# A change to a kernel

A Trainium2 kernel in raw Bass. Each change is traced through the code before it is run; then its result is given, and at the end why.

## The inputs

From the reference program:

~~~python
kernel_name = 'mk_prb_d1_jaxref_r8_bf320b'
_drawn_inputs = setup_inputs
def setup_inputs(seed: int=0):
    np.random.seed(seed)
    _w = jnp.asarray
    def _L0_attn_setup():
        import jax, jax.numpy as jnp
        import numpy as np
        B, S, D, H = (2, 256, 256, 16)
        HD = D // H
        NEG = jnp.float32(-1000000000.0)
        key = jax.random.key(seed)
        ks = jax.random.split(key, 6)
        slopes = np.array([2 ** (-8.0 * (i + 1) / H) for i in range(H)], dtype=np.float32)
        return {'hidden_states': jax.random.normal(ks[0], (B, S, D), jnp.float32), 'qkv_w': jax.random.normal(ks[1], (3 * D, D), jnp.float32) * (1.0 / np.sqrt(D)), 'qkv_b': jax.random.normal(ks[2], (3 * D,), jnp.float32) * 0.01, 'out_w': jax.random.normal(ks[3], (D, D), jnp.float32) * (1.0 / np.sqrt(D)), 'out_b': jax.random.normal(ks[4], (D,), jnp.float32) * 0.01, 'alibi_slopes': jnp.asarray(slopes)}
    _L0_attn_in = _L0_attn_setup()
    def _L0_ffn_setup():
        import jax, jax.numpy as jnp
        import numpy as np
        B, S, H = (1, 128, 256)
        F = 128
        E = 16
        K = 2
        NS = 1
        ROUTE_SCALE = 1.0
        key = jax.random.key(seed)
        ks = jax.random.split(key, 8)
        def w(k, shape, fan_in):
            return jax.random.normal(k, shape, jnp.float32) * fan_in ** (-0.5)
        return {'hidden_states': jax.random.normal(ks[0], (B, S, H), jnp.float32), 'gate_w': w(ks[1], (H, E), H), 'expert_bias': jnp.zeros((E,), jnp.float32), 'shared_gate_w': w(ks[2], (H, F * NS), H), 'shared_up_w': w(ks[3], (H, F * NS), H), 'shared_down_w': w(ks[4], (F * NS, H), F * NS), 'experts_gate_up': w(ks[5], (E, H, 2 * F), H), 'experts_down': w(ks[6], (E, F, H), F)}
    _L0_ffn_in = _L0_ffn_setup()
    _d = {'L0_attn_hidden_states': _L0_attn_in['hidden_states'], 'L0_attn_qkv_w': _L0_attn_in['qkv_w'], 'L0_attn_qkv_b': _L0_attn_in['qkv_b'], 'L0_attn_out_w': _L0_attn_in['out_w'], 'L0_attn_out_b': _L0_attn_in['out_b'], 'L0_attn_alibi_slopes': _L0_attn_in['alibi_slopes'], 'L0_ffn_gate_w': _L0_ffn_in['gate_w'], 'L0_ffn_expert_bias': _L0_ffn_in['expert_bias'], 'L0_ffn_shared_gate_w': _L0_ffn_in['shared_gate_w'], 'L0_ffn_shared_up_w': _L0_ffn_in['shared_up_w'], 'L0_ffn_shared_down_w': _L0_ffn_in['shared_down_w'], 'L0_ffn_experts_gate_up': _L0_ffn_in['experts_gate_up'], 'L0_ffn_experts_down': _L0_ffn_in['experts_down']}
    _x0 = _d['L0_attn_hidden_states']
    _d['L0_attn_hidden_states'] = jax.random.normal(jax.random.fold_in(jax.random.key(seed), 1), (2, 1024, 256), dtype=_x0.dtype)
    del _x0
    return _d
def setup_inputs(seed=0):
    import zlib
    import numpy as np
    out = dict(_drawn_inputs(seed))
    spreads = {'L0_ffn_expert_bias': (0.0, 0.1)}
    factors = {'L0_attn_qkv_b': 5.958, 'L0_attn_out_b': 7.617}
    for name, (base, spread) in spreads.items():
        noise = np.random.default_rng([zlib.crc32(name.encode()), seed]).standard_normal(out[name].shape)
        drawn = base * np.exp(spread * noise) if base else spread * noise
        out[name] = jnp.asarray(drawn.astype(out[name].dtype))
    for name, factor in factors.items():
        out[name] = (out[name] * factor).astype(out[name].dtype)
    return out
~~~

## The kernel

This version passes the check below. Parts that the changes do not touch are left out, as marked.

~~~python
from contextlib import ExitStack
import numpy as np
import concourse.bass as bass
import concourse.mybir as mybir
F32 = mybir.dt.float32
F32R = mybir.dt.float32r
BF16 = mybir.dt.bfloat16
I32 = mybir.dt.int32
ALU = mybir.AluOpType
ACT = mybir.ActivationFunctionType
AX = mybir.AxisListType
P = 128
B, S, D, H = 2, 1024, 256, 16
HD = D // H
T = B * S
TT = T // P
KC = D // P
E, F, K_TOP = 16, 128, 2
NT = (K_TOP * T + E * (P - 1)) // P + 1
NT = -(-NT // 4) * 4
SLOTS = NT * P
HG = 4
NG = B * H // HG
QT = S // P
CH = 512
NEG = -1.0e30
LN_EPS = 1e-5
Q_PARTS = (0, 0, 0, 1, 1, 2)
K_PARTS = (0, 1, 2, 0, 1, 0)
AUX0 = 6 * HD
N_ALIBI = 12
N0 = AUX0 + N_ALIBI
K_MAX = N0
K_EXP = N0 + 3
N_AUX = K_EXP - AUX0
AUXP = H // 2 * N_AUX
STEPS = [(qc, kb) for qc in range(2) for kb in range(4 * qc + 4)]
NS = len(STEPS)
def max_pieces():
    out = [(0, 0, 4), (1, 0, 2), (1, 2, 2)]
    for qt in range(2, QT):
        out += [(qt, j, 1) for j in range(HG)]
    return out
PIECES = max_pieces()
NP = len(PIECES) + 1
RING = 4
EARLY = 7
def schedule():
    items = [("exp", s, j) for s in range(NS) for j in range(HG)]
    exp_cost = [CH - max(0, STEPS[s][1] * P - STEPS[s][0] * CH) + 230 for _, s, _ in items]
    pieces = []
    for (ahead, ps), (start, end) in WINDOWS:
        cost = [(1 + PIECES[p][0]) * P * PIECES[p][2] + 200 if p < NP - 1 else 100 for p in ps]
        pieces += [(start + (end - start) * sum(cost[:n]) / sum(cost), ahead, p) for n, p in enumerate(ps)]
    pieces.sort()
    out, now = [], 0
    for item, cost in zip(items, exp_cost):
        out.append(item)
        if item[2] == OUT_AFTER:
            out.append(("out", item[1]))
        now += cost / sum(exp_cost)
        while pieces and pieces[0][0] <= now:
            out.append(("max", *pieces.pop(0)[1:]))
    return out + [("max", *x[1:]) for x in pieces]
FIRST_HALF = 11
WINDOWS = [((1, range(EARLY, FIRST_HALF)), (0.0, 0.17)), ((1, range(FIRST_HALF, NP)), (0.17, 0.84)),
           ((2, range(EARLY)), (0.85, 1.0))]
OUT_AFTER = 2
ORDER = schedule()
FINAL = ([("divide", n) for n in range(2 * NG - 2)] + [("project", t) for t in range(QT)]
         + [("divide", n) for n in range(2 * NG - 2, 2 * NG)] + [("project", t) for t in range(QT, B * QT)])
BESIDE = 2 * NG - 2 + QT
def constants():
    bf = mybir.dt.np(BF16)
    k = np.arange(P)
    above = np.where(k[None, :] > k[:, None], NEG, 0.0)
    pos = np.arange(S)
    a, b, one = pos // 8 * 8, pos % 8, np.ones(S)
    tq = np.stack([one, a, one, b] * 3 + [one] * 3)
    tk = np.stack([a, one, b, one] * 3 + [one] * 3)
    coef = np.zeros((N_AUX, 2, 4), np.float32)
    for r in range(N_ALIBI):
        if r % 2 == 0:
            coef[r, 0, r // 4] = 1
            coef[r, 1, 3] = 1
        else:
            coef[r, 0, 3] = 1
            coef[r, 1, r // 4] = -1
    coef[N_ALIBI:, 1, 3] = 1
    e = np.arange(E)
    row = np.concatenate([E - e, (e[None, :] < e[:, None]).ravel(), np.tile(P * e, E), np.repeat(np.arange(NT), E)])
    sel = np.zeros((P, P), np.float32)
    for m in range(P):
        sel[m // 32 * 32 + HD, m] = 1
    perm = np.zeros((P, P), np.float32)
    perm[k, k // (P // 2) * (P // 2) + k % HD * HG + k // HD % HG] = 1
    lower = (k[:, None] < k[None, :]).astype(np.float32)
    return {
        "c_ident": np.eye(P, dtype=np.float32),
        "c_perm": perm,
        "c_bf": np.concatenate([np.eye(P), above, above.T, lower, np.ones((P, P))], 1).astype(bf),
        "c_pos": np.tile(np.concatenate([tq, tk], 1), (H // 2, 1)).astype(bf),
        "c_coef": np.tile(coef.reshape(N_AUX, 8), (H // 2, 1)),
        "c_sel": sel,
        "c_row": row.astype(np.float32),
    }
def build(nc, x, qkv_w, qkv_b, out_w, out_b, slopes, gate_w, ebias, sg_w, su_w, sd_w, e_gu, e_dn,
          c_ident, c_perm, c_bf, c_pos, c_coef, c_sel, c_row, y):
    ctx = ExitStack()
    with ctx:
        def sb(name, shape, dt=F32):
            return ctx.enter_context(nc.sbuf_tensor(name, shape, dt))
        def sem(name):
            return ctx.enter_context(nc.semaphore(name))
        x_sb = sb("x_sb", [P, TT, D])
        wo_t = sb("wo_t", [P, H // HG, D])
        ident = sb("ident", [P, P])
        cbf = sb("cbf", [P, 5 * P], BF16)
        sel = sb("sel", [P, P])
        v_sb = sb("v_sb", [P, NG, QT, HG * HD])
        yg = sb("yg", [P, 4, D])
        mx = sb("mx", [P, 2, HG * QT])
        nr = sb("nr", [HG * QT, 2, 3, P], BF16)
        nrf = sb("nrf", [HG * QT, 2, P])
        slot_i = sb("slot_i", [P, K_TOP, TT], I32)
        eid = sb("eid", [P, NT], I32)
        gates = sb("gates", [P, K_TOP, TT])
        mv_pad = sb("mv_pad", [P, 12])
        vg = sb("vg", [P, 2, QT, HG, 32])
        ps = ctx.enter_context(nc.psum_tensor("ps", [P, 8 * CH], F32))
        with nc.sbuf_tensor("xh", [P, KC, T], F32R) as xh, nc.sbuf_tensor("xl", [P, KC, T], F32R) as xl:
            pass
        qs = sb("qs", [P, 2, HG, S], BF16)
        ks = sb("ks", [P, 2, HG, S], BF16)
        with ExitStack() as early:
            def tmp(name, shape, dt=F32):
                return early.enter_context(nc.sbuf_tensor(name, shape, dt))
            xn = tmp("xn", [P, TT, D])
            with ExitStack() as first:
                parts = first.enter_context(nc.sbuf_tensor("parts", [P, RING, 3, CH], BF16))
                part_r = first.enter_context(nc.sbuf_tensor("part_r", [P, RING, CH], F32))
# ... lines 142 to 180 left out
            with ExitStack() as first:
                te_h = first.enter_context(nc.sbuf_tensor("te_h", [P, 2, F], F32))
                hh = first.enter_context(nc.sbuf_tensor("hh", [P, 2, F], F32))
            with nc.sbuf_tensor("logits_t", [E, T], F32) as logits_t:
                pass
            th = tmp("th", [P, 2, CH])
            hsh = tmp("hsh", [P, 2, CH])
            with ExitStack() as first:
                def now(name, shape, dt=F32):
                    return first.enter_context(nc.sbuf_tensor(name, shape, dt))
                w_nat = now("w_nat", [P, 6, D])
                wo_nat = now("wo_nat", [P, KC, H // HG, HG, 32])
                pos_t = now("pos_t", [AUXP, 2 * S], BF16)
                aux = now("aux", [AUXP, 4, S], BF16)
            w_dn = tmp("w_dn", [P, E, D])
            x_in = tmp("x_in", [P, 4, D])
            xt = tmp("xt", [P, 2, KC, P])
        pt = sb("pt", [P, 2, HG, CH])
        inv = sb("inv", [P, 2, CH])
        ot = sb("ot", [P, NG, S])
        def bank(n, w=CH, m=P):
            return ps[0:m, n * CH:n * CH + w]
        idb = cbf[:, 0:P]
        mask_q = cbf[:, P:2 * P]
        mask_k = cbf[:, 2 * P:3 * P]
        qkd = nc.dram_tensor("qk_parts", [2, 3, NG, HD, HG, S], BF16, kind="Internal").ap()
        auxd = nc.dram_tensor("aux_rows", [2, NG, HG, N_AUX, S], BF16, kind="Internal").ap()
        xsd = nc.dram_tensor("sorted_tokens", [SLOTS, D], F32, kind="Internal").ap()
        ysd = nc.dram_tensor("sorted_outputs", [SLOTS, D], F32, kind="Internal").ap()
        s_x = [sem(f"x_loaded{i}") for i in range(4)]
        s_w = sem("w_loaded")
        s_c = sem("consts_loaded")
        s_wo = sem("wo_loaded")
        s_ws = sem("small_weights_loaded")
        s_wgu = sem("expert_gate_up_loaded")
        s_wdn = sem("expert_down_loaded")
        s_zero = sem("zeroed")
# ... lines 218 to 256 left out
        s_dn = sem("tile_out_ready")
        s_yo = sem("tile_out_evacuated")
        s_ys = [sem(f"tile_out_stored{i}") for i in range(4)]
        s_ga = [sem(f"rows_gathered{i}") for i in range(4)]
        s_gw = sem("rows_weighed")
        s_gad = sem("rows_added")
        s_ld = [[[sem(f"{side}_half{half}_loaded{p}") for p in range(2)] for half in range(2)] for side in "qk"]
        s_first = [[[sem(f"first_{side}_half{half}_loaded{p}") for p in range(2)] for half in range(2)] for side in "qk"]
        s_vg = sem("vg_ready")
        s_mxr = sem("max_scores_ready")
        s_mxf = sem("max_slot_freed")
        s_nstep = sem("neg_step")
        s_n = sem("neg_ready")
        s_nl = [sem(f"neg_loaded{p}") for p in range(2)]
        s_st = sem("scores_ready")
        s_exp = sem("exp_done")
        s_pv = sem("pv_done")
        s_ev = sem("out_evacuated")
        s_fin = sem("final_step_ready")
        s_inv = sem("final_bank_freed")
        s_dv = sem("divided")
        s_y = sem("y_stored")
        block = ctx.enter_context(nc.Block())
        JOBS = ([("w", kc, c) for kc in range(KC) for c in range(3)] + [("o", oc, 0) for oc in range(2)]
                + [("b", 0, 0)] + [("x", n, 0) for n in range(TT // 2)]
                + [("g", n, 0) for n in range(T // CH)] + [("r", 0, 0)]
                + [("qk", fc, tc) for tc in range(2) for fc in range(4)] + [("k", 0, 0)]
                + [("qk", fc, tc) for tc in range(2, 4) for fc in range(4)] + [("v", n, 0) for n in range(TT // 2)])
        at = {kind: next(n for n, j in enumerate(JOBS) if j[0] == kind) for kind in ("x", "g")}
        X0, G0 = at["x"], at["g"]
        QKJ = [n for n, j in enumerate(JOBS) if j[0] == "qk"]
        NJ, NQK = len(JOBS), len(QKJ)
        HI_OF = [sum(j[0] in ("w", "x", "qk") for j in JOBS[:n + 1]) for n in range(NJ)]
        OUT_BANK = 3
        EXP_CREDIT, PV_CREDIT, MX_CREDIT = 3, 2, 2
        DMA = 16
        N_CONST = 10
        LOADS = 4
        SC = HD ** -0.5
        def load(queue, side, g, par, half, loaded):
            dst, order, done = (qs, ks)[side], (Q_PARTS, K_PARTS)[side], loaded[side][half][par]
            cols = slice(half * CH, (half + 1) * CH)
            for t0, n in ((0, 3), (3, 2), (5, 1)):
                p0 = order[t0]
                if side == 0:
                    src = qkd[0, p0:p0 + 1, bass.ds(g, 1), :, :, cols].rearrange("n g d j s -> (g n) d j s")
                    src = src.broadcast_to([n, HD, HG, CH])
                else:
                    src = qkd[1, 0:n, bass.ds(g, 1), :, :, cols].rearrange("n g d j s -> (g n) d j s")
                queue.dma_start(dst[HD * t0:HD * (t0 + n), par, :, cols], src).then_inc(done, DMA)
            rows = (N_ALIBI, N_AUX)[side]
            queue.dma_start(dst[AUX0:AUX0 + rows, par, :, cols],
                         auxd[side, bass.ds(g, 1), :, 0:rows, cols].rearrange("g j r s -> r (g j) s")
                         ).then_inc(done, DMA)
        @block.sync
        def _(sp):
# ... lines 313 to 333 left out
            for i in range(NQK):
                _, fc, tc = JOBS[QKJ[i]]
                side, g0 = fc // 2, tc // 2 * 4 + fc % 2 * 2
                cols = slice(tc % 2 * CH, (tc % 2 + 1) * CH)
                sp.wait_ge(s_res, i + 1)
                sp.dma_start(qkd[side, :, g0:g0 + 2, :, :, cols].rearrange("n g d j s -> (g d j) n s"),
                             parts[:, i % RING, :, :]).then_inc(s_parts[i % RING], DMA)
            for stored in s_parts:
# ... lines 342 to 344 left out
            def load_tile(k, u):
                sp.dma_start(x_in[:, u, :], xsd[bass.ds(k * P, P), :]).then_inc(s_xin[u], DMA)
            def store_tile(k, u):
                sp.wait_ge(s_yo, k + 1)
                sp.dma_start(ysd[bass.ds(k * P, P), :], y_out[:, u, :]).then_inc(s_ys[u], DMA)
            for k in range(4):
                load_tile(k, k)
            def store_neg(g, par):
                sp.wait_ge(s_n, g + 1)
                for r in range(3):
                    sp.dma_start(qs[N0 + r:N0 + r + 1, par, :, :].rearrange("o j (t c) -> o (j t) c", c=P),
                                 nr[:, par, r, :]).then_inc(s_nl[par], DMA)
            def next_tile(k, u):
                sp.wait_ge(s_tx, k - 3)
                load_tile(k, u)
# ... lines 360 to 367 left out
                store_tile(k, k % 4)
            store_neg(0, 0)
            def group(g, par, ahead):
                if ahead >= 2:
                    sp.wait_ge(s_st, g * (HG * NS) + HG * 4)
                    load(sp, 0, g + 2, par, 0, s_ld)
                    sp.wait_ge(s_st, g * (HG * NS) + HG * 8)
                    load(sp, 1, g + 2, par, 0, s_ld)
                if ahead >= 1:
                    store_neg(g + 1, 1 - par)
                if ahead >= 2:
                    sp.wait_ge(s_st, g * (HG * NS) + HG * NS)
                    load(sp, 0, g + 2, par, 1, s_ld)
                    load(sp, 1, g + 2, par, 1, s_ld)
            with sp.Fori(0, NG // 2 - 1) as i:
                group(i * 2, 0, 2)
                group(i * 2 + 1, 1, 2)
            group(NG - 2, 0, 1)
            yv = y.rearrange("b (t p) d -> p (b t) d", p=P)
            for t in range(TT):
                sp.wait_ge(s_inv, FINAL.index(("project", t)) + 1)
                sp.dma_start(yv[:, t, :], x_sb[:, t, :]).then_inc(s_y, DMA)
            sp.wait_ge(s_y, DMA * TT)
        @block.gpsimd
        def _(pool):
            g_ = nc.gpsimd
            step = [0]
            def link(ins):
                ins.then_inc(s_pool, 1)
                step[0] += 1
                pool.wait_ge(s_pool, step[0])
            g_.memset(y_out[:, :, :], 0.0).then_inc(s_zero, 1)
            g_.memset(wo_nat[:, :, :, :, :], 0.0).then_inc(s_zero, 1)
            g_.memset(eps_t[:, :], LN_EPS).then_inc(s_zero, 1)
            g_.memset(mv_pad[:, 0:1], 0.0).then_inc(s_pv, PV_CREDIT)
            g_.memset(mv_pad[:, 1:2], 0.0).then_inc(s_ev, 1)
            for n in range(8):
                g_.memset(mv_pad[:, 3 + n:4 + n], 0.0).then_inc(s_ld[n // 4][n // 2 % 2][n % 2], LOADS * DMA)
            link(g_.memset(vg[:, :, :, :, :], 0.0))
            link(g_.memset(vg[:, :, :, :, HD:HD + 1], 1.0))
            pool.wait_ge(s_c, DMA * N_CONST)
            g_.tensor_copy(qkb_row[:, :].rearrange("p (g d j) -> p g j d", j=HG, d=HD),
                           qkb_in[:, :].rearrange("p (g j d) -> p g j d", j=HG, d=HD)).then_inc(s_bias, 1)
            link(g_.tensor_copy(sl[:, 0, :], slope_in[:, :]))
            link(g_.tensor_tensor(slr[:, 1, :], slope_in[:, :], sl[:, 0, :], ALU.subtract))
# ... lines 413 to 415 left out
            for side in range(2):
                c = coef_t[:, 4 * side:4 * side + 4]
                link(g_.tensor_scalar(cq[:, side, :], sl[:, 0, :], c[:, 0:1], c[:, 3:4], ALU.mult, ALU.add))
                for k in (1, 2):
                    link(g_.tensor_scalar(slr[:, 0, :], sl[:, k, :], c[:, k:k + 1], None, ALU.mult))
                    link(g_.tensor_tensor(cq[:, side, :], cq[:, side, :], slr[:, 0, :], ALU.add))
            pool.wait_ge(s_slot, 1)
            pool.wait_ge(s_clear, NT // 4 * DMA)
            for t in range(TT):
                for k in range(K_TOP):
                    g_.indirect_dma_start(out=xsd, out_offset=bass.IndirectOffsetOnAxis(ap=slot_i[:, k, t:t + 1], axis=0),
                                          in_=xn[:, t, :], in_offset=None).then_inc(s_scat, DMA)
            def copy_v(g, par):
                g_.tensor_copy(vg[:, par, :, :, 0:HD],
                               v_sb[:, bass.ds(g, 1), :, :].rearrange("p g t (j d) -> p (g t) j d", d=HD)
                               ).then_inc(s_vg, 1)
            pool.wait_ge(s_free, NJ)
            copy_v(0, 0)
            copy_v(1, 1)
            pool.wait_ge(s_sh, TT // 2)
            for stored in s_parts:
                pool.wait_ge(stored, DMA * NQK // RING)
            for g in range(2):
                for half in range(2):
                    load(pool, 0, g, g, half, s_first)
                    load(pool, 1, g, g, half, s_first)
            for u in range(4):
                pool.wait_ge(s_ys[u], NT // 4 * DMA)
            pool.wait_ge(s_sha, TT // 2)
            def copy_next(i, par):
                pool.wait_ge(s_pv, PV_CREDIT + i * (2 * NS) + NS * (par + 1))
                copy_v(i * 2 + par + 2, par)
            def gather(n):
                t, k = n // K_TOP, n % K_TOP
                g_.indirect_dma_start(out=yg[:, n % 4, :], out_offset=None, in_=ysd,
                                      in_offset=bass.IndirectOffsetOnAxis(ap=slot_i[:, k, t:t + 1], axis=0)
                                      ).then_inc(s_ga[n % 4], DMA)
            for n in range(3):
                gather(n)
            for n in range(K_TOP * TT):
                if n == K_TOP * TT // 2:
                    copy_next(0, 0)
                if n + 3 < K_TOP * TT:
                    if n >= 1:
                        pool.wait_ge(s_gad, n)
                    gather(n + 3)
                t, k = n // K_TOP, n % K_TOP
                pool.wait_ge(s_ga[n % 4], DMA * (n // 4 + 1))
                g_.tensor_scalar(yg[:, n % 4, :], yg[:, n % 4, :], gates[:, k, t:t + 1], None, ALU.mult
                                 ).then_inc(s_gw, 1)
                pool.wait_ge(s_gw, n + 1)
                if n >= 1:
                    pool.wait_ge(s_gad, n)
                g_.tensor_tensor(x_sb[:, t, :], x_sb[:, t, :], yg[:, n % 4, :], ALU.add).then_inc(s_gad, 1)
            copy_next(0, 1)
            with pool.Fori(1, NG // 2 - 1) as i:
                for par in range(2):
                    copy_next(i, par)
        @block.scalar
        def _(act):
            sc = nc.scalar
            act.dma_start(ident[:, :], c_ident).then_inc(s_id, DMA)
            act.dma_start(perm[:, :], c_perm).then_inc(s_id, DMA)
            for dst, src in ((cbf, c_bf), (pos_t, c_pos), (coef_t, c_coef), (sel, c_sel)):
                act.dma_start(dst[:, :], src).then_inc(s_c, DMA)
            for half in range(2):
                heads = slopes[half * H // 2:(half + 1) * H // 2].rearrange("(h o) -> h o", o=1)
                act.dma_start(slope_in[:, half:half + 1], heads.unsqueeze(1).broadcast_to([H // 2, N_AUX, 1])
                              ).then_inc(s_c, DMA)
            act.dma_start(qkb_in[:, :], qkv_b[0:2 * D].rearrange("(c p) -> c p", p=P)).then_inc(s_c, DMA)
            act.dma_start(vb[:, :], qkv_b[2 * D:3 * D].partition_broadcast(P)).then_inc(s_c, DMA)
            act.dma_start(row[:, :], c_row.partition_broadcast(P)).then_inc(s_c, DMA)
            act.dma_start(eb[:, :], ebias.partition_broadcast(P)).then_inc(s_c, DMA)
            act.wait_ge(s_zero, 2)
            for oc in range(KC):
                act.dma_start(wo_nat[:, oc, :, :, 0:HD].rearrange("p g j d -> p (g j) d"),
                              out_w[oc * P:(oc + 1) * P, :].rearrange("p (h d) -> p h d", d=HD)).then_inc(s_wo, DMA)
            act.dma_start(wo_nat[:, :, 0, 0, HD:HD + 1].rearrange("p c o -> p (c o)"),
                          out_b.rearrange("(c p) -> p c", p=P), allow_slow_non_contiguous=True).then_inc(s_wo, DMA)
            act.dma_start(gw[:, :, :], gate_w.rearrange("(c p) e -> p c e", p=P)).then_inc(s_ws, DMA)
# ... lines 496 to 498 left out
            def high(n):
                kind, a, b = JOBS[n]
                src = bank(n % 8)
                if kind in ("w", "x", "qk", "r"):
                    act.wait_ge(s_job, n + 1)
# ... lines 504 to 512 left out
                elif kind == "qk":
                    i = QKJ.index(n)
                    if i == 0:
                        act.wait_ge(s_qkb, 2)
# ... lines 517 to 521 left out
            def middle(i):
                act.wait_ge(s_free, QKJ[i] + 1)
                sc.activation(parts[:, i % RING, 1, :], part_r[:, i % RING, :], ACT.Copy).then_inc(s_mid, 1)
# ... lines 525 to 537 left out
            for c in range(4):
                act.wait_ge(s_g1, c + 1)
                if c >= 2:
                    act.wait_ge(s_h, c - 1)
                sc.activation(th[:, c % 2, :], bank(2 * c), ACT.Tanh, scale=0.5).then_inc(s_th, 1)
            def evacuate_x(k, v):
                act.wait_ge(s_tx, k + 1)
                sc.activation(xt[:, v, :, :], bank(v, KC * P).rearrange("p (c n) -> p c n", c=KC), ACT.Copy
                              ).then_inc(s_xt, 1)
            def tile_tanh(k, v):
                act.wait_ge(s_gu, k + 1)
                sc.activation(te_h[:, v, :], bank(2 + v, F), ACT.Tanh, scale=0.5).then_inc(s_tt, 1)
            def tile_step(k, u, left):
                v = u % 2
                act.wait_ge(s_tht, k + 1)
                sc.activation(ht[:, v, :], bank(4 + v, P), ACT.Copy).then_inc(s_ht, 1)
                if left > 2:
                    tile_tanh(k + 2, v)
                if left > 3:
                    evacuate_x(k + 3, 1 - v)
# ... lines 558 to 568 left out
            def exps(g, s, par):
                qc, kb = STEPS[s]
                lo = max(0, kb * P - qc * CH)
                for j in range(HG):
                    n = HG * s + j
                    act.wait_ge(s_st, g * (HG * NS) + n + 1)
                    if j == 0:
                        act.wait_ge(s_pv, g * NS + s + 1)
                    sc.activation(pt[:, s % 2, j, lo:CH], bank(n % 3)[:, lo:CH], ACT.Exp).then_inc(s_exp, 1)
            def evacuate(g, qc):
                act.wait_ge(s_pv, PV_CREDIT + g * NS + (4 if qc == 0 else NS))
                sc.activation(ot[:, bass.ds(g, 1), qc * CH:(qc + 1) * CH].rearrange("p g s -> p (g s)"),
                              bank(OUT_BANK), ACT.Copy).then_inc(s_ev, 1)
            def pair(g):
                for s in range(2 * NS):
                    par, st = s // NS, s % NS
                    exps(g + par, st, par)
                    if st == 4:
                        evacuate(g + par, 0)
                    if s == NS:
                        evacuate(g, 1)
                evacuate(g + 1, 1)
# ... lines 591 to 594 left out
        def _(dve):
# ... lines 596 to 604 left out
            def last_part(i):
                dve.wait_ge(s_mid, i + 1)
                v.tensor_tensor(parts[:, i % RING, 2, :], part_r[:, i % RING, :], parts[:, i % RING, 1, :],
                                ALU.subtract).then_inc(s_res, 1)
            def low(n):
# ... lines 610 to 612 left out
                if kind == "w":
                    dve.wait_ge(s_hi, HI_OF[n])
                    v.scalar_tensor_tensor(wl[:, a, b * D:(b + 1) * D], src[:, 0:D], SC if b == 0 else 1.0,
                                           wh[:, a, b * D:(b + 1) * D], ALU.mult, ALU.subtract).then_inc(s_free, 1)
                elif kind == "o":
                    v.tensor_copy(wo_t[:, :, a * P:(a + 1) * P],
                                  src.rearrange("p (g n) -> p g n", n=P)).then_inc(s_free, 1)
                elif kind == "b":
                    v.tensor_scalar(qkb[:, 0:2], src[:, 0:2], SC, None, ALU.mult).then_inc(s_qkb, 1)
                    v.tensor_copy(qkb[:, 2:4], src[:, 2:4]).then_inc(s_qkb, 1)
                    dve.wait_ge(s_qkb, 2)
# ... lines 624 to 652 left out
            def then(ins):
                ins.then_inc(s_r, 1)
                steps[0] += 1
                dve.wait_ge(s_r, steps[0])
            def over_e(ap):
                return ap.unsqueeze(2).broadcast_to([P, TT, E])
            def over_t(ap):
                return ap.unsqueeze(1).broadcast_to([P, TT, E])
# ... lines 661 to 687 left out
            def place():
# ... lines 689 to 705 left out
                then(v.reduce_sum(eid_f[:, :], et, axis=AX.X))
                v.tensor_scalar(eid[:, :], eid_f[:, :], float(E - 1), None, ALU.min).then_inc(s_free, 1)
            for n in range(X0):
                low(n)
            dve.wait_ge(s_std, 1)
            v.reciprocal(rstd[:, :], std[:, :]).then_inc(s_ln, 1)
            dve.wait_ge(s_ln, 2 * TT + 1)
            for t in range(TT):
                v.tensor_scalar(xn[:, t, :], x_sb[:, t, :], mv[:, t, 0:1], rstd[:, t:t + 1],
                                ALU.subtract, ALU.mult).then_inc(s_xn, 1)
            for n in range(X0, G0):
                low(n)
# ... lines 718 to 721 left out
            for n in range(4):
                side, half = n // 2, n % 2
                v.tensor_scalar(aux[:, n, :], pos_t[:, side * S:(side + 1) * S], cq[:, side, half:half + 1], None,
                                ALU.mult).then_inc(s_aux, 1)
            for n in range(G0, NJ):
                low(n)
# ... lines 728 to 738 left out
            for n in range(TT // 2):
                dve.wait_ge(s_sh, n + 1)
                xs = x_sb[:, 2 * n:2 * n + 2, :].rearrange("p t d -> p (t d)")
                v.tensor_tensor(xs, xs, bank(n), ALU.add).then_inc(s_sha, 1)
            def tile_hidden(k, w):
                dve.wait_ge(s_tt, k + 1)
                v.scalar_tensor_tensor(te_h[:, w, :], te_h[:, w, :], 1.0, bank(2 + w, F), ALU.add, ALU.mult
                                       ).then_inc(s_tstep, 1)
                dve.wait_ge(s_tstep, k + 1)
                v.scalar_tensor_tensor(hh[:, w, :], te_h[:, w, :], 0.5, ps[:, (2 + w) * CH + F:(2 + w) * CH + 2 * F],
                                       ALU.mult, ALU.mult).then_inc(s_hh, 1)
            def tile_step(k, u, left, stored):
                dve.wait_ge(s_dn, k + 1)
                if stored is not None:
                    dve.wait_ge(s_ys[u], stored)
                v.tensor_copy(y_out[:, u, :], bank(6 + u % 2, D)).then_inc(s_yo, 1)
                if left > 2:
                    tile_hidden(k + 2, u % 2)
            for k in range(2):
                tile_hidden(k, k)
            for u in range(4):
                tile_step(u, u, 4, None)
            with dve.Fori(1, NT // 4 - 1) as i:
                for u in range(4):
# ... lines 763 to 765 left out
            def maxima(g, par, p):
                n = g * NP + p
                qt, j0, nj = PIECES[p]
                w = (qt + 1) * P
                dve.wait_ge(s_mxr, n + 1)
                src = ps[:, (4 + 2 * (p % 2)) * CH:(4 + 2 * (p % 2)) * CH + nj * w].rearrange("p (j w) -> p j w", j=nj)
                dst = mx[:, par, :].rearrange("p (j t) -> p j t", j=HG)[:, j0:j0 + nj, qt]
                last = v.reduce_max(dst, src, axis=AX.X)
                last.then_inc(s_mxf, 1)
            def negate(g, par):
                dve.wait_ge(s_mxr, (g + 1) * NP)
                src = bank(6, P, HG * QT)
                v.tensor_scalar(nr[:, par, 0, :], src, -1.0, None, ALU.mult).then_inc(s_nstep, 1)
                dve.wait_ge(s_nstep, g * 2 + 1)
                v.scalar_tensor_tensor(nrf[:, par, :], src, -1.0, nr[:, par, 0, :], ALU.mult,
                                       ALU.subtract).then_inc(s_mxf, 1)
                dve.wait_ge(s_mxf, MX_CREDIT + (g + 1) * NP)
                v.tensor_copy(nr[:, par, 1, :], nrf[:, par, :]).then_inc(s_nstep, 1)
                dve.wait_ge(s_nstep, g * 2 + 2)
                v.tensor_tensor(nr[:, par, 2, :], nrf[:, par, :], nr[:, par, 1, :], ALU.subtract).then_inc(s_n, 1)
            def beside(g, par, ahead):
                for dg, p in [x[1:] for x in ORDER if x[0] == "max"]:
                    if dg > ahead:
                        continue
                    q = (par + dg) % 2
                    if p == NP - 1:
                        negate(g + dg, q)
                    else:
                        maxima(g + dg, q, p)
            for p in range(NP - 1):
                maxima(0, 0, p)
            negate(0, 0)
            for p in range(EARLY):
                maxima(1, 1, p)
            with dve.Fori(0, NG // 2 - 1) as i:
                for par in range(2):
                    beside(i * 2 + par, par, 2)
            beside(NG - 2, 0, 1)
            dve.wait_ge(s_gad, K_TOP * TT)
            for m, (kind, n) in enumerate(FINAL):
                dve.wait_ge(s_fin, m + 1)
                if kind == "divide":
                    v.reciprocal(inv[:, n % 2, :], bank(4 + m % 4)).then_inc(s_inv, 1)
                    dve.wait_ge(s_inv, m + 1)
                    o = ot[:, n // 2, n % 2 * CH:(n % 2 + 1) * CH]
                    v.tensor_tensor(o, o, inv[:, n % 2, :], ALU.mult).then_inc(s_dv, 1)
                else:
                    v.tensor_tensor(x_sb[:, n, :], x_sb[:, n, :], bank(4 + m % 4, D), ALU.add).then_inc(s_inv, 1)
        @block.tensor
        def _(pe):
            te = nc.tensor
            def split_product(out, sides, first=True, last=True):
                ops = [(l, r) for (ah, al, bh, bl) in sides for l, r in ((al, bh), (ah, bl), (ah, bh))]
                for k, (l, r) in enumerate(ops):
                    ins = te.matmul(out, l, r, start=k == 0, stop=k == len(ops) - 1)
                return ins
            pe.wait_ge(s_id, 2 * DMA)
            for n, (kind, a, b) in enumerate(JOBS):
                out = bank(n % 8)
                if n >= 8:
                    pe.wait_ge(s_free, n - 7)
                if kind == "w":
                    pe.wait_ge(s_w, DMA)
                    for k in range(2):
                        ins = te.matmul(out[:, k * P:(k + 1) * P], w_nat[:, 2 * b + k, a * P:(a + 1) * P],
                                        (perm, perm, ident)[b][:, :], start=True, stop=True)
                elif kind == "o":
                    pe.wait_ge(s_wo, 3 * DMA)
                    for hg in range(H // HG):
                        ins = te.transpose(out[:, hg * P:(hg + 1) * P],
                                           wo_nat[:, a, hg, :, :].rearrange("p j d -> p (j d)"), ident[:, :])
                elif kind == "b":
                    pe.wait_ge(s_bias, 1)
                    ins = te.transpose(out[:, 0:4], qkb_row[:, :], ident[0:4, 0:4])
                elif kind == "x":
                    pe.wait_ge(s_xn, 2 * a + 2)
                    for k in range(4):
                        ins = te.transpose(out[:, k * P:(k + 1) * P],
                                           xn[:, 2 * a + k // 2, k % 2 * P:(k % 2 + 1) * P], ident[:, :])
                elif kind == "g":
# ... lines 846 to 851 left out
                    for k, (l, r) in enumerate(ops):
                        ins = te.matmul(out[0:E, :], l, r, start=k == 0, stop=k == len(ops) - 1)
                elif kind == "r":
                    pe.wait_ge(s_free, n)
                    for t in range(TT):
                        ins = te.transpose(out[:, t * E:(t + 1) * E], logits_t[:, t * P:(t + 1) * P],
                                           ident[0:E, 0:E])
                elif kind == "k":
                    pe.wait_ge(s_c, DMA * N_CONST)
                    pe.wait_ge(s_picked, 1)
                    for t in range(TT):
                        te.matmul(out[:, TT * E:TT * E + E], cbf[:, 4 * P:5 * P], picked[:, t, :],
                                  start=t == 0, stop=t == TT - 1)
                    te.matmul(out[:, 0:TT * E], cbf[:, 3 * P:4 * P], picked[:, :, :].rearrange("p t e -> p (t e)"),
# ... lines 866 to 880 left out
            def shared_down(c):
                pe.wait_ge(s_h, c + 1)
                for t in range(4):
                    ins = te.matmul(ps[:, 2 * c * CH + t * D:2 * c * CH + (t + 1) * D],
                                    hsh[:, c % 2, t * P:(t + 1) * P], wsd[:, :], start=True, stop=True)
                    if t % 2:
                        ins.then_inc(s_sh, 1)
# ... lines 888 to 897 left out
            def tile_in(k, u, need):
                pe.wait_ge(s_xin[u], need)
                for c in range(KC):
                    ins = te.transpose(ps[:, (u % 2) * CH + c * P:(u % 2) * CH + (c + 1) * P],
                                       x_in[:, u, c * P:(c + 1) * P], ident[:, :])
                ins.then_inc(s_tx, 1)
            def expert_of(k):
                return pe.value_load(eid[0:1, bass.ds(k, 1)], min_val=0, max_val=E - 1)
            def gate_up(k, w):
                e = expert_of(k)
                pe.wait_ge(s_xt, k + 1)
                for c in range(KC):
                    ins = te.matmul(bank(2 + w, 2 * F), xt[:, w, c, :],
                                    w_gu[:, bass.ds(e, 1), c, :].rearrange("p o f -> p (o f)"),
                                    start=c == 0, stop=c == KC - 1)
                ins.then_inc(s_gu, 1)
            def tile_step(k, u, left, need):
                w = u % 2
                pe.wait_ge(s_hh, k + 1)
                te.transpose(bank(4 + w, P), hh[:, w, :], ident[:, :]).then_inc(s_tht, 1)
                if left > 2:
                    gate_up(k + 2, w)
                if left > 3:
                    tile_in(k + 3, (u + 3) % 4, need)
                e = expert_of(k)
                pe.wait_ge(s_ht, k + 1)
                te.matmul(bank(6 + w, D), ht[:, w, :], w_dn[:, bass.ds(e, 1), :].rearrange("p o f -> p (o f)"),
                          start=True, stop=True).then_inc(s_dn, 1)
# ... lines 926 to 939 left out
            def max_scores(g, par, p):
                pe.wait_ge(s_mxf, g * NP + p + 1)
                base = (4 + 2 * (p % 2)) * CH
                if p == NP - 1:
                    pe.wait_ge(s_mxf, MX_CREDIT + g * NP + NP - 1)
                    te.transpose(bank(6, P, HG * QT), mx[:, par, :], ident[:, :]).then_inc(s_mxr, 1)
                    return
                qt, j0, nj = PIECES[p]
                w = (qt + 1) * P
                for j in range(j0, j0 + nj):
                    at = base + (j - j0) * w
                    q = qs[0:K_MAX, par, j, qt * P:(qt + 1) * P]
                    for c in range(0, w, CH):
                        e = min(w, c + CH)
                        te.matmul(ps[:, at + c:at + e], q, ks[0:K_MAX, par, j, c:e], start=True, stop=e < w)
                    ins = te.matmul(ps[:, at + w - P:at + w], idb, mask_q, start=False, stop=True)
                ins.then_inc(s_mxr, 1)
            def exp_scores(g, s, par, heads):
                qc, kb = STEPS[s]
                lo = max(0, kb * P - qc * CH)
                diag = kb * P >= qc * CH
                for j in heads:
                    n = HG * s + j
                    pe.wait_ge(s_exp, g * (HG * NS) + n + 1)
                    out = bank(n % 3)
                    ins = te.matmul(out[:, lo:CH], ks[0:K_EXP, par, j, kb * P:(kb + 1) * P],
                                    qs[0:K_EXP, par, j, qc * CH + lo:(qc + 1) * CH], start=True, stop=not diag)
                    if diag:
                        ins = te.matmul(out[:, lo:lo + P], idb, mask_k, start=False, stop=True)
                    ins.then_inc(s_st, 1)
            def weigh(g, s, par):
                qc, kb = STEPS[s]
                lo = max(0, kb * P - qc * CH)
                pe.wait_ge(s_exp, EXP_CREDIT + g * (HG * NS) + HG * (s + 1))
                if kb == 0:
                    pe.wait_ge(s_ev, g * 2 + qc + 1)
                for j in range(HG):
                    ins = te.matmul(ps[32 * j:32 * j + 32, OUT_BANK * CH + lo:(OUT_BANK + 1) * CH], vg[:, par, kb, j, :],
                                    pt[:, s % 2, j, lo:CH], start=kb == 0, stop=kb == 4 * qc + 3,
                                    tile_position=(0, 32 * j))
                ins.then_inc(s_pv, 1)
            def final(m):
                kind, n = FINAL[m]
                if m == 0:
                    pe.wait_ge(s_mxf, MX_CREDIT + NG * NP)
                if m >= 4:
                    pe.wait_ge(s_inv, m - 3)
                if kind == "divide":
                    pe.wait_ge(s_ev, n + 2)
                    ins = te.matmul(bank(4 + m % 4), sel[:, :], ot[:, n // 2, n % 2 * CH:(n % 2 + 1) * CH],
                                    start=True, stop=True)
                else:
                    pe.wait_ge(s_dv, NG * (n // QT + 1))
                    for hg in range(H // HG):
                        ins = te.matmul(bank(4 + m % 4, D), ot[:, n // QT * 4 + hg, n % QT * P:(n % QT + 1) * P],
                                        wo_t[:, hg, :], start=hg == 0, stop=hg == 3)
                ins.then_inc(s_fin, 1)
            def pair(g, last, count):
                beside = 0
                for par in range(2):
                    pe.wait_ge(s_nl[par], count * (3 * DMA))
                    pe.wait_ge(s_vg, g + par + 1)
                    for kind, a, b in [(*x, 0)[:3] for x in ORDER]:
                        if kind == "exp":
                            exp_scores(g + par, a, par, [b])
                            if last and par:
                                while beside * HG * NS < (HG * a + b - 6) * BESIDE:
                                    final(beside)
                                    beside += 1
                        elif kind == "out" and a + par:
                            weigh(g + par - (a == 0), (a - 1) % NS, par - (a == 0))
                        elif kind == "max" and not (last and a + par > 1):
                            q = (par + a) % 2
                            if b in (0, FIRST_HALF):
# ... lines 1014 to 1024 left out
            for side in range(2):
                pe.wait_ge(s_first[side][1][1], LOADS * DMA)
            with pe.Fori(0, NG // 2 - 1) as i:
                pair(i * 2, False, i + 1)
            beside = pair(NG - 2, True, NG // 2)
            for m in range(beside, len(FINAL)):
                final(m)
NAMES = {
# ... lines 1033 to 1037 left out
def kernel(**inputs):
    import concourse.bacc as bacc
    from concourse.bass_utils import run_bass_kernel_spmd
    nc = bacc.Bacc("TRN2", target_bir_lowering=False, num_devices=1)
    arrays = {short: np.ascontiguousarray(inputs[name]) for name, short in NAMES.items()}
    arrays.update(constants())
    args = [nc.dram_tensor(k, a.shape, mybir.dt.from_np(a.dtype), kind="ExternalInput").ap()
            for k, a in arrays.items()]
    out = nc.dram_tensor("y", (B, S, D), F32, kind="ExternalOutput").ap()
    build(nc, *args, out)
    return run_bass_kernel_spmd(nc, [arrays], core_ids=[0]).results[0]["y"]
~~~

## The check

Each version is built for the chip and then run in the instruction-level simulator with its race detector on. The run must end, and the outputs must be finite and agree with the reference within bounds. A version can fail by a data race, a semaphore race, a deadlock, NaN or inf, wrong values, a read of memory that it has not written, or a refusal by the build. The simulator fills memory that was never written with NaN and refuses most reads of bytes that still belong to an earlier tile.

## Change 1, to the kernel above

~~~diff
--- before.py
+++ after.py
@@ -69,7 +69,8 @@
 ORDER = schedule()
 FINAL = ([("divide", n) for n in range(2 * NG - 2)] + [("project", t) for t in range(QT)]
          + [("divide", n) for n in range(2 * NG - 2, 2 * NG)] + [("project", t) for t in range(QT, B * QT)])
-BESIDE = 2 * NG - 2 + QT
+BESIDE = 2 * NG - 2 + 3
+SUMS_AT = BESIDE + 1
 def constants():
     bf = mybir.dt.np(BF16)
     k = np.arange(P)
@@ -89,9 +90,7 @@
     coef[N_ALIBI:, 1, 3] = 1
     e = np.arange(E)
     row = np.concatenate([E - e, (e[None, :] < e[:, None]).ravel(), np.tile(P * e, E), np.repeat(np.arange(NT), E)])
-    sel = np.zeros((P, P), np.float32)
-    for m in range(P):
-        sel[m // 32 * 32 + HD, m] = 1
+    sel = (np.arange(P)[None, :] // 32 == np.arange(HG)[:, None]).astype(np.float32)
     perm = np.zeros((P, P), np.float32)
     perm[k, k // (P // 2) * (P // 2) + k % HD * HG + k // HD % HG] = 1
     lower = (k[:, None] < k[None, :]).astype(np.float32)
@@ -116,7 +115,7 @@
         wo_t = sb("wo_t", [P, H // HG, D])
         ident = sb("ident", [P, P])
         cbf = sb("cbf", [P, 5 * P], BF16)
-        sel = sb("sel", [P, P])
+        sel = sb("sel", [HG, P])
         v_sb = sb("v_sb", [P, NG, QT, HG * HD])
         yg = sb("yg", [P, 4, D])
         mx = sb("mx", [P, 2, HG * QT])
@@ -196,7 +195,8 @@
             x_in = tmp("x_in", [P, 4, D])
             xt = tmp("xt", [P, 2, KC, P])
         pt = sb("pt", [P, 2, HG, CH])
-        inv = sb("inv", [P, 2, CH])
+        sums = sb("sums", [P, 2, NG, HG * S // P])
+        inv = sb("inv", [HG, NG, S])
         ot = sb("ot", [P, NG, S])
         def bank(n, w=CH, m=P):
             return ps[0:m, n * CH:n * CH + w]
@@ -272,9 +272,11 @@
         s_exp = sem("exp_done")
         s_pv = sem("pv_done")
         s_ev = sem("out_evacuated")
+        s_sums = [sem(f"sums_spread{i}") for i in range(3)]
+        s_rec = sem("sums_inverted")
+        s_invd = [sem(f"inverted_sums_in_rows{g}") for g in range(NG)]
         s_fin = sem("final_step_ready")
         s_inv = sem("final_bank_freed")
-        s_dv = sem("divided")
         s_y = sem("y_stored")
         block = ctx.enter_context(nc.Block())
         JOBS = ([("w", kc, c) for kc in range(KC) for c in range(3)] + [("o", oc, 0) for oc in range(2)]
@@ -383,6 +385,10 @@
                 group(i * 2, 0, 2)
                 group(i * 2 + 1, 1, 2)
             group(NG - 2, 0, 1)
+            for g in range(NG):
+                sp.wait_ge(s_rec, max(0, g - (NG - 3)) + 1)
+                sp.dma_start(inv[:, g, :].rearrange("j (c s) -> j c s", s=HG * S // P), sums[:, 1, g, :]
+                             ).then_inc(s_invd[g], DMA)
             yv = y.rearrange("b (t p) d -> p (b t) d", p=P)
             for t in range(TT):
                 sp.wait_ge(s_inv, FINAL.index(("project", t)) + 1)
@@ -467,10 +473,20 @@
                 if n >= 1:
                     pool.wait_ge(s_gad, n)
                 g_.tensor_tensor(x_sb[:, t, :], x_sb[:, t, :], yg[:, n % 4, :], ALU.add).then_inc(s_gad, 1)
+            def spread_sums(g, spread):
+                pool.wait_ge(s_ev, g * 2 + 3)
+                pool.dma_start(sums[:, 0, bass.ds(g, 1), :].rearrange("p g s -> p (g s)"),
+                               ot[HD::32, bass.ds(g, 1), :].rearrange("j g (c s) -> j (g c) s", s=HG * S // P)
+                               ).then_inc(spread, DMA)
             copy_next(0, 1)
+            for g in range(2):
+                spread_sums(g, s_sums[0])
             with pool.Fori(1, NG // 2 - 1) as i:
                 for par in range(2):
                     copy_next(i, par)
+                    spread_sums(i * 2 + par, s_sums[0])
+            for g in range(NG - 2, NG):
+                spread_sums(g, s_sums[g - (NG - 3)])
         @block.scalar
         def _(act):
             sc = nc.scalar
@@ -801,14 +817,19 @@
                 for par in range(2):
                     beside(i * 2 + par, par, 2)
             beside(NG - 2, 0, 1)
+            def invert(g0, g1):
+                dve.wait_ge(s_sums[max(0, g0 - (NG - 3))], (g1 - g0) * DMA)
+                v.reciprocal(sums[:, 1, g0:g1, :], sums[:, 0, g0:g1, :]).then_inc(s_rec, 1)
+            invert(0, NG - 2)
+            invert(NG - 2, NG - 1)
             dve.wait_ge(s_gad, K_TOP * TT)
             for m, (kind, n) in enumerate(FINAL):
+                if m == SUMS_AT:
+                    invert(NG - 1, NG)
                 dve.wait_ge(s_fin, m + 1)
                 if kind == "divide":
-                    v.reciprocal(inv[:, n % 2, :], bank(4 + m % 4)).then_inc(s_inv, 1)
-                    dve.wait_ge(s_inv, m + 1)
                     o = ot[:, n // 2, n % 2 * CH:(n % 2 + 1) * CH]
-                    v.tensor_tensor(o, o, inv[:, n % 2, :], ALU.mult).then_inc(s_dv, 1)
+                    v.tensor_tensor(o, o, bank(4 + m % 4), ALU.mult).then_inc(s_inv, 1)
                 else:
                     v.tensor_tensor(x_sb[:, n, :], x_sb[:, n, :], bank(4 + m % 4, D), ALU.add).then_inc(s_inv, 1)
         @block.tensor
@@ -985,11 +1006,12 @@
                 if m >= 4:
                     pe.wait_ge(s_inv, m - 3)
                 if kind == "divide":
-                    pe.wait_ge(s_ev, n + 2)
-                    ins = te.matmul(bank(4 + m % 4), sel[:, :], ot[:, n // 2, n % 2 * CH:(n % 2 + 1) * CH],
+                    pe.wait_ge(s_invd[n // 2], DMA)
+                    ins = te.matmul(bank(4 + m % 4), sel[:, :], inv[:, n // 2, n % 2 * CH:(n % 2 + 1) * CH],
                                     start=True, stop=True)
                 else:
-                    pe.wait_ge(s_dv, NG * (n // QT + 1))
+                    if n % QT == 0:
+                        pe.wait_ge(s_inv, FINAL.index(("divide", NG * (n // QT + 1) - 1)) + 1)
                     for hg in range(H // HG):
                         ins = te.matmul(bank(4 + m % 4, D), ot[:, n // QT * 4 + hg, n % QT * P:(n % QT + 1) * P],
                                         wo_t[:, hg, :], start=hg == 0, stop=hg == 3)
~~~

### Trace

1. The diff, hunk by hunk.
 - `BESIDE` goes from 2*8-2+8 = 22 to 14+3 = 17; `SUMS_AT` = 18 is new.
 - `sel` becomes [4,128], host and SBUF; ones where m//32 == j.
 - New `sums` [P,2,8,32] F32, 2048 B per partition; `inv` goes from [P,2,512] (4096 B) to [4,8,1024] (32768 B).
 - Semaphores: three `s_sums`, `s_rec`, eight `s_invd` added; `s_dv` removed.
 - SP: eight DMAs `sums[:,1,g,:]` to `inv[:,g,:]`.
 - Pool: `spread_sums`, from rows `ot[HD::32]` to `sums[:,0,g]`.
 - DVE: `invert`; the divide multiplies by PSUM directly.
 - PE: the divide reads `inv`; project waits on `s_inv`.

2. Space. `sel` stays 512 B per partition. Growth is 2048 + 32768 - 4096 = 30720 B per partition. The passing total: x_sb 16384, wo_t 4096, ident 512, cbf 1280, sel 512, v_sb 8*8*64*4 = 16384, yg 4096, mx 256, nr 1536, nrf 1024, slot_i 128, eid 4*NT. NT = (4096+2032)//128+1 = 48, so 192. gates 128, mv_pad 48, vg 2*8*4*32*4 = 8192, qs 16384, ks 16384. The sum is 87536 B. After the early scope closes: pt 16384 if F32, inv 4096, ot 32768, now with 30720 more: 83968. Total 171504 B against about 208 KiB = 212992 B. That part fits. `pt`, `sums`, `inv` and `ot` overlay the early region.

3. What do the new addresses overlay? The early region starts at about 87536 with xn 16384 B, to about 103920. Then come `first` scopes whose sizes are partly omitted. pt occupies about 87536 to 103920, exactly xn. Formerly inv took about 103920 to 108016 and ot about 108016 to 140784. Now sums takes about 103920 to 105968, inv about 105968 to 138736, ot about 138736 to 171504. The alias question is whether an early buffer in use during attention overlaps. The first attention write to ot is `evacuate(0, 0)` on ACT, after scores of group 0 and hence after PE finished the tile phase. w_dn is 16*256*4 = 16384 B, x_in 4096 B, xt 2048 B. They are read by PE in the tile phase, which precedes attention in PE order. y_out is stored by SP from SBUF; those stores are waited on by pool through `s_ys[u]` before the gathers. Does ot's new range hold y_out? y_out's declaration is in omitted lines 142 to 180.

4. Could y_out be under ot while the stores of the last tiles still read it? ACT's first evacuate waits `s_pv >= 2+4`. PE's attention starts after `s_nl[0]` reached 48, which follows `store_neg` on SP, issued after the final `store_tile`. In the passing code ot spans about 108016 to 140784, and the new span is about 138736 to 171504, so the bytes from about 140784 to 171504 are new. The orders: vg for group 0 waits `s_vg >= 1`, before the ys waits. Pool's copy_next(0,0) waits on pv. So whether evacuate of group 0 is ordered after the last y_out store is not worked out here; lines 558 to 568 and 926 to 939 are left out and may hold such a wait. The placement of y_out is left out as well, so nothing can be rested on it. pt overlays xn, whose scatter DMAs must also be waited for by unprinted lines or through s_scat.

5. Other late readers from the early region: `nr`, `yg`, `gates`, `slot_i` live outside. sums is first written by Pool after group 0's second evacuation and after half the gathers, which come after `s_ys[u]` complete. inv is written at the end. Both are safely late, behind all stores and the tile phase. Pool's DMA program order follows `s_sha` and `s_ys`, so the new low buffers close. Only ot's move stays open.

6. `spread_sums` timing. s_ev starts at 1 from the memset. ACT evacuations in order: (0,0), (0,1), (1,0), (1,1)... For g=0, `s_ev >= 3` means two evacuations, both halves of group 0. For g=7, 17 = 1+16. In the pair loop, s==12 evacuates (g,1) and st==4 of par 1 at s=16 evacuates (g+1,0): order kept. Closed.

7. Deadlock on Pool: spread_sums(1) before the Fori waits s_ev >= 5, ACT's group 1 end, evacuated after its pv. Do PE, ACT or DVE need Pool then? copy_next(1,0) supplies vg for group 4, waiting pv of group 2. PE group 2 waits `s_vg >= 3`; copy_next(0,0) supplied it, while group 3 needs copy_next(0,1). That waits `s_pv >= 2+24`, before the spreads. Group 1's last evacuation, `evacuate(g+1, 1)`, follows exps of group 1 and its last weigh. The last weigh of a par=0 group is issued by PE at ("out",0) of the next par: `a + par` with a=0 needs par=1. For the pair's final step, par=1's s=11 weigh lies in omitted lines 1014 to 1024, presumably at the end of pair; it needs no Pool product of group 2 if issued there. PE par=1 ("out",0) calls weigh(g, 11, 0), fitting. Were it issued at the next pair, `a + par` = 0 would skip it, so it must stand at pair's end. In the loop with i=1, par=0: copy_next waits 2+24+12 = pv through group 2, then spread_sums(2) waits s_ev >= 7, evacuate(2,1), run at s==NS on ACT after exps of group 3 step 0. Does group 3 step 0 need Pool's later work? Group 3's v was copied by copy_next(0,1), before. The ORDER's OUT for step 0 in par 1 weighs group 2's last, after `s_vg >= 4`, already met. ACT's exps(3, 0) needs s_st from PE and `s_pv >= 36+1` only. No cycle. At i=1 par=1: copy_next needs pv 50, fed by groups through 3, then s_ev >= 9. At i=2: copies for groups 6 and 7, spreads of 4 and 5. After: spreads 6, 7. All groups 0..7 covered once.

8. Semaphores for DMA: s_sums[0] counts groups 0..5, wait 6*16 = 96, the full total: (g1-g0)*DMA with g0=0, index max(0,-5)=0. invert(6,7): index 1, wait 16. invert(7,8): index 2, wait 16. Spreads: g=6 gives index 1, g=7 index 2. Intermediate counts are never awaited. Closed.
 The DMA inside Fori from Pool adds 16 to s_sums[0], a dynamic source offset only in the free dim, as with other dynamic accesses.

9. Shape and legality of the spread: source `ot[HD::32]` is rows 16, 48, 80, 112, four partitions with step 32 rows. View j (g c) s with c=32, s=32: [4,32,32]. Destination [128,32], partition p. Counts 4096 each; element order j*1024+c*32+s maps to p = 32j+c. Balanced split of dim 0 128 against 4x32: the source keeps partition in dim 0 with later steps inside the row; the destination is partition dim 0. If the builder reshaped the destination to [4,32,32], a non-leading dim would step partitions, which the Trainium skill's DMA page warns mis-addresses. As written each pattern has partitions in dim 0 alone, and nothing printed reshapes it. The shapes differ as [4,32,32] against [128,32]. The passing store_neg does the mirror: `qs[N0+r, par].rearrange("o j (t c) -> o (j t) c")` shape [1,32,128] against nr [32,128], on SP. So unequal shapes with equal counts build there; here Pool issues it and the leading dim is 4 rather than 1. Is a shape comparison different there? The same method is written for both; k divides both slowest dims, 4 and 128, giving 4 engines of 32 partitions each: consistent.

10. SP return DMA: dest [4,32,32] against [128,32], the mirror. inv[j,g,c*32+s] = sums[32j+c,1,g,s]. Right. SP waits s_rec: g ≤ 5 gives 1, g=6 gives 2, g=7 gives 3. s_rec rises by three inverts. Invert's order is read-after-write across a DMA wait only. Each s_invd[g] has one DMA.

11. Row HD of each 32-block in ot holds the sum of exp, since vg column 16 is 1.0. The divide writes o over all 128 partitions, including row 16; is it after the spread read it? The chain runs spread, s_sums, invert, s_rec, SP DMA, s_invd, PE, s_fin, DVE multiply. Ordered. After the multiply row 16 is sum times 1/sum = 1, which feeds out_b. wo_nat's bias sits only in head 0. Rows 17..31 are 0 times finite.
 The matmul of `sel` K=4, M=128 with inv K=4, N=512 F32 yields inv at 32j+.. : sum_j sel[j,m]*inv[j,s]. Partitions 0..3, same start. fp32 into one bank. Good.
 The c_sel load `sel[:, :]` from [4,128] matches; still one DMA, N_CONST unchanged.

12. DVE multiply reads one SBUF and one PSUM input, start partition 0. s_inv: before, the divide's reciprocal incremented it; now the multiply does, one per m. `s_inv >= m-3` frees bank 4+m%4. SP's project wait FINAL.index+1 stays valid.

13. Project: at n=0, index of ("divide",7) is 7, wait s_inv >= 8. At n=8 ("divide",15) sits at m = 14+8+1 = 23, wait 24. Other n follow on PE. Batch 0 uses ot groups 0..3, batch 1 groups 4..7. Complete.

14. Deadlock on BESIDE. FINAL[0..13] divide groups 0..6; m=14..16 projects. Beside ones are issued when `beside*96*2... `: HG*NS = 48; beside*48 < (4a+b-6)*17, at most (47-6)*17 = 697, so beside to 15 (14*48=672<697). m=0..14 issue while group 7 is scored. Divide 12, 13 need s_invd[6]: spread of group 6 needs `s_ev >= 15`, evacuate(6,1) at ACT s==NS after exps(7,0). PE must have issued group 7 step 0 and the weigh of 6's last step by then. m=0 issues when 4a+b-6 > 0, n=7, step 1; ("out",0) was after step 0's index OUT_AFTER tuple. item[2]==2 is j=2, so weigh(6,11) came at n=2. All group 0..5 spreads need Pool through s_ev 13, and evacuate(5,1) ends the prior pair. Divide 0 requires invert(0,6), on DVE after beside(6,0,1). DVE's beside(6) covers maxima of group 7, all scored by PE in pair(6) par=0 (`a + par > 1` skip). PE m=0 waits `s_mxf >= 2+8*NP` and the max pieces precede it: par=1 with a=0 is excluded by a≥1, and par 0 has ahead 1. Good. invert(6,7) then needs spread 6, met via ACT exps(7,0), independent of anything DVE does after beside(6). No cycle.
 DVE blocks at invert(7,8) at m=18 = SUMS_AT: it needs s_ev >= 17, whole group 7. It has done m ≤ 17, so PE can issue m ≤ 21; PE beside stops at 15. No cycle. m=18..21 are projects of DVE after the invert; divide 14 at m=22 needs s_invd[7], invert done. `s_gad` wait precedes: Pool adds are earlier in Pool order. Closed.
 SP: s_invd waits precede y stores; nothing waits in a circle since SP waits only s_rec, and inverts need no y store.

15. Race on sums: invert(0,6) reads sums[:,0,0:6] while Pool writes group 6, 7: disjoint. x_sb: PE m=14.. adds on DVE after s_gad. ot bank reads by PE divide no longer happen. ACT's writes of ot[6], ot[7] against DVE's divides: DVE multiply of ot[:,6] follows s_invd[6], downstream of s_ev 15. PE project reads ot only of waited groups.
 s_ev: the PE wait removed was `s_ev >= n+2`; the chain replaces it. For group 7 DVE observes through Pool's DMA. Fine.

16. Weighing. The open point is step 4, ot's move over early buffers whose guards are partly unseen, and the unequal DMA shapes of step 9, whose mirror form exists. The riskiest new access is the multiply overwriting row 16 of ot, closed by `pe.wait_ge(s_invd[n // 2], DMA)`. The forecast is a pass.

Verdict before the run: it passes the check (chance of passing: 77 in 100).

### Result

The version passed the check.

## Why change 1 passed

A near version failed with a semaphore race:

~~~text
SemaphoreRace: Pool (I-1040) increments semaphore 195:sums_spread from 96 to 112 and is not ordered after DVE (I-2836)'s wait for it >= 96, which can be met by Pool (I-959) (incremented it to 16), Pool (I-961) (incremented it to 32), Pool (I-1002) (incremented it to 48), Pool (I-1036) (incremented it to 64), Pool (I-1002) (incremented it to 80), Pool (I-1036) (incremented it to 96) and also by Pool (I-961) (incremented it to 32), Pool (I-1002) (incremented it to 48), Pool (I-1036) (incremented it to 64), Pool (I-1002) (incremented it to 80), Pool (I-1036) (incremented it to 96) and this update: on hardware the wait may pass after either.
~~~

From that version to this one:

~~~diff
--- before.py
+++ after.py
@@ -273,5 +273,5 @@
         s_pv = sem("pv_done")
         s_ev = sem("out_evacuated")
-        s_sums = sem("sums_spread")
+        s_sums = [sem(f"sums_spread{i}") for i in range(3)]
         s_rec = sem("sums_inverted")
         s_invd = [sem(f"inverted_sums_in_rows{g}") for g in range(NG)]
@@ -474,18 +474,18 @@
                     pool.wait_ge(s_gad, n)
                 g_.tensor_tensor(x_sb[:, t, :], x_sb[:, t, :], yg[:, n % 4, :], ALU.add).then_inc(s_gad, 1)
-            def spread_sums(g):
+            def spread_sums(g, spread):
                 pool.wait_ge(s_ev, g * 2 + 3)
                 pool.dma_start(sums[:, 0, bass.ds(g, 1), :].rearrange("p g s -> p (g s)"),
                                ot[HD::32, bass.ds(g, 1), :].rearrange("j g (c s) -> j (g c) s", s=HG * S // P)
-                               ).then_inc(s_sums, DMA)
+                               ).then_inc(spread, DMA)
             copy_next(0, 1)
             for g in range(2):
-                spread_sums(g)
+                spread_sums(g, s_sums[0])
             with pool.Fori(1, NG // 2 - 1) as i:
                 for par in range(2):
                     copy_next(i, par)
-                    spread_sums(i * 2 + par)
+                    spread_sums(i * 2 + par, s_sums[0])
             for g in range(NG - 2, NG):
-                spread_sums(g)
+                spread_sums(g, s_sums[g - (NG - 3)])
         @block.scalar
         def _(act):
@@ -819,5 +819,5 @@
             beside(NG - 2, 0, 1)
             def invert(g0, g1):
-                dve.wait_ge(s_sums, g1 * DMA)
+                dve.wait_ge(s_sums[max(0, g0 - (NG - 3))], (g1 - g0) * DMA)
                 v.reciprocal(sums[:, 1, g0:g1, :], sums[:, 0, g0:g1, :]).then_inc(s_rec, 1)
             invert(0, NG - 2)
~~~

The easiest place to break was the count that DVE takes on the spread DMAs. `invert(0, NG - 2)` needs six of the eight spreads, and Pool does not wait for DVE before it issues the seventh.

In the near version all eight incremented one `s_sums`, and the wait was `dve.wait_ge(s_sums, g1 * DMA)`, 6*16 = 96. The message says that Pool I-1040, incrementing from 96 to 112, is not ordered after DVE I-2836's wait for 96. It lists a second set that omits I-959 and includes this update. I-1040 is likely the spread of group 6. With that set the reciprocal could read group 0's sums before they land.

Here groups 0 to 5 use `s_sums[0]`, and `spread_sums(g, s_sums[g - (NG - 3)])` gives groups 6 and 7 indices 1 and 2. The waits are `(g1 - g0) * DMA`: 96, 16 and 16. Each is the whole total that its semaphore ever receives, so no other increment can stand in.

The rule comes from the message. The Trainium skill's DMA page agrees: DMAs in flight on one semaphore can fill each other's count, and DMAs are not ordered among themselves.

On a chip. No chip run of this version is shown, and a pass in the simulator leaves that open.

The trace in hindsight. Step 8 decided it: "Intermediate counts are never awaited" is exactly what separates this version from the near one, recounted as 96 of 96, 16 of 16 and 16 of 16. Step 16 named another access as the riskiest, the overwrite of row 16 of `ot`.

Step 5 understates the order in "after half the gathers": `spread_sums` follows the whole loop of K_TOP*TT = 32 gathers. Step 14 is false in "SP: s_invd waits precede y stores": SP waits on `s_rec` there and its DMAs only increment `s_invd`; the waits on `s_invd` are PE's.

Step 4 left `ot`'s move over unprinted buffers open, and steps 3 and 7 also rested on left-out lines; step 7 guessed the last weigh "presumably at the end of pair". Step 9 left the unequal DMA shapes open. The pass settles these doubts for the build and simulator.

To carry over. When DMAs spread over a loop can be in flight together and report to one semaphore, and a consumer waits for only some of them, check that each wait equals everything its semaphore can receive by then, or that later DMAs are issued only after the wait.
